# A change to a kernel

A Trainium2 kernel in Tile. Each change is traced through the code before it is run; then its result is given, and at the end why.

## The inputs

From the reference program:

~~~python
kernel_name = 'mk_gnn_preln_d4_gnn_r16_18b6f2'
~~~

The reference program's inputs, by name, type and shape:

~~~text
x: float32 [3125, 128]
src: int32 [100000]
dst: int32 [100000]
edge_attr_16: float32 [100000, 16]
edge_type_8: int32 [100000]
edge_weight: float32 [100000]
L0_gnn_W: float32 [128, 128]
L0_gnn_att_src: float32 [8, 16]
L0_gnn_att_dst: float32 [8, 16]
L0_gnn_bias: float32 [128]
L0_gnn_gamma: float32 [128]
L0_gnn_beta: float32 [128]
L1_gnn_comp1: float32 [8, 8]
L1_gnn_V1: float32 [8, 128, 128]
L1_gnn_bias1: float32 [128]
L1_gnn_comp2: float32 [8, 8]
L1_gnn_V2: float32 [8, 128, 128]
L1_gnn_bias2: float32 [128]
L2_gnn_Wq: float32 [128, 512]
L2_gnn_bq: float32 [512]
L2_gnn_Wk: float32 [128, 512]
L2_gnn_bk: float32 [512]
L2_gnn_Wv: float32 [128, 512]
L2_gnn_bv: float32 [512]
L2_gnn_Wskip: float32 [128, 128]
L2_gnn_bskip: float32 [128]
L2_gnn_Wbeta: float32 [384]
L2_gnn_gn_weight: float32 [128]
L2_gnn_gn_bias: float32 [128]
L2_gnn_gn_mean_scale: float32 [128]
L3_gnn_ee_w1: float32 [16, 128]
L3_gnn_ee_b1: float32 [128]
L3_gnn_ee_g1: float32 [128]
L3_gnn_ee_bb1: float32 [128]
L3_gnn_ee_w2: float32 [128, 128]
L3_gnn_ee_b2: float32 [128]
L3_gnn_mlp_w1: float32 [128, 128]
L3_gnn_mlp_b1: float32 [128]
L3_gnn_mlp_g1: float32 [128]
L3_gnn_mlp_bb1: float32 [128]
L3_gnn_mlp_w2: float32 [128, 128]
L3_gnn_mlp_b2: float32 [128]
L3_gnn_mlp_g2: float32 [128]
L3_gnn_mlp_bb2: float32 [128]
~~~

## The kernel

This version passes the check below.

~~~python
from contextlib import ExitStack
import concourse.bass as bass
import concourse.tile as tile
from concourse import mybir
from concourse._compat import with_exitstack
from concourse.masks import make_identity
F32 = mybir.dt.float32
BF16 = mybir.dt.bfloat16
I32 = mybir.dt.int32
AF = mybir.ActivationFunctionType
OP = mybir.AluOpType
AX = mybir.AxisListType
PSUM = bass.MemoryType.PSUM
DRAM = bass.MemoryType.DRAM
N, B, NB, D = 3125, 125, 25, 128
E, NCK, G = 100000, 800, 8
NG = NCK // G
R, RH = 8, 4
NN = N * N
BIG = 1e30
PIECES = [(i * 500, min(500, N - i * 500)) for i in range(7)]
ROWS = ['L0_gnn_bias', 'L0_gnn_gamma', 'L0_gnn_beta', 'L2_gnn_bskip', 'L2_gnn_gn_weight',
        'L2_gnn_gn_bias', 'L2_gnn_gn_mean_scale', 'L3_gnn_ee_b2']
COLS = ['L1_gnn_bias1', 'L1_gnn_bias2', 'L3_gnn_ee_b1', 'L3_gnn_ee_g1', 'L3_gnn_ee_bb1',
        'L3_gnn_mlp_b1', 'L3_gnn_mlp_g1', 'L3_gnn_mlp_bb1', 'L3_gnn_mlp_b2', 'L3_gnn_mlp_g2',
        'L3_gnn_mlp_bb2']
def ap_of(t, offset, pattern):
    return bass.AP(tensor=t.tensor, offset=t.offset + offset, ap=pattern)
@with_exitstack
def gnn_kernel(ctx: ExitStack, tc: tile.TileContext, a: dict, out: bass.AP, upto=9):
    nc = tc.nc
    V, S, T, Q = nc.vector, nc.scalar, nc.tensor, nc.sync
    const = ctx.enter_context(tc.tile_pool(name="const", bufs=1))
    dram = ctx.enter_context(tc.tile_pool(name="dram", bufs=1, space=DRAM))
    cnt = dram.tile([NN + B, 1], F32, name="cnt")
    wadj = [dram.tile([NN + B, RH], F32, name=f"wadj{i}") for i in range(R // RH)]
    esum = dram.tile([N + B, D], F32, name="esum")
    ident = const.tile([128, 128], F32, name="ident")
    make_identity(nc, ident)
    ones = const.tile([128, 128], F32, name="ones")
    V.memset(ones, 1.0)
    eps5 = const.tile([128, 1], F32, name="eps5")
    V.memset(eps5, 1e-5)
    x = const.tile([B, NB, D], F32, name="x")
    Q.dma_start(x, a['x'].rearrange("(b p) f -> p b f", p=B))
    rows = const.tile([B, len(ROWS), D], F32, name="rows")
    Q.dma_start(rows, ap_of(a['rows'], 0, [[0, B], [D, len(ROWS)], [1, D]]))
    row = {n: rows[:, i, :] for i, n in enumerate(ROWS)}
    cols = const.tile([D, len(COLS)], F32, name="cols")
    Q.dma_start(cols, a['cols'])
    col = {n: cols[:, i:i + 1] for i, n in enumerate(COLS)}
    deg = const.tile([B, NB], F32, name="deg")
    def bcast(v, n=NB):
        return v[:, None, :].to_broadcast([v.shape[0], n, v.shape[1]])
    def scale_shift(p, mean, var, gamma, beta, name):
        sc = p.tile([D, 1], F32, name=name + "_sc")
        S.activation(sc, var, AF.Sqrt, bias=eps5)
        V.reciprocal(sc, sc)
        V.tensor_mul(sc, sc, gamma)
        sh = p.tile([D, 1], F32, name=name + "_sh")
        V.tensor_mul(sh, mean, sc)
        V.tensor_sub(sh, beta, sh)
        return sc, sh
    keep = ExitStack()
    kp = keep.enter_context(tc.tile_pool(name="keep", bufs=1))
    idx_w = kp.tile([B, NCK], I32, name="idx_w")
    vsum = kp.tile([B, NCK, 1 + R], F32, name="vsum")
    with tc.tile_pool(name="g1", bufs=1) as g1, tc.tile_pool(name="g2", bufs=2) as g2:
        src = g1.tile([B, NCK], I32, name="src")
        Q.dma_start(src, a['src_c'])
        dst = g1.tile([B, NCK], I32, name="dst")
        S.dma_start(dst, a['dst_c'])
        typ = g1.tile([B, NCK], I32, name="typ")
        Q.dma_start(typ, a['type_c'])
        wgt = g1.tile([B, NCK], F32, name="wgt")
        S.dma_start(wgt, a['weight_c'])
        ZW, ZR = N, 5
        zero = g1.tile([B, ZW], F32, name="zero")
        V.memset(zero, 0.0)
        def clear(t, width):
            per = NN // B * width
            for i, o in enumerate(range(0, per, ZR * ZW)):
                (Q, S)[i % 2].dma_start(ap_of(t, o, [[per, B], [ZW, ZR], [1, ZW]]),
                                        zero[:, None, :].to_broadcast([B, ZR, ZW]))
            Q.dma_start(ap_of(t, NN * width, [[width, B], [1, width]]), zero[:, :width])
        Q.dma_start(ap_of(esum, 0, [[NB * D, B], [1, N]]), zero)
        S.dma_start(ap_of(esum, N, [[NB * D, B], [1, NB * D - N]]), zero[:, :NB * D - N])
        Q.dma_start(ap_of(esum, N * D, [[D, B], [1, D]]), zero[:, :D])
        clear(cnt, 1)
        def load_attr(q):
            t = g2.tile([128, 4, B], F32, name="attr", bufs=4)
            (Q, S)[q % 2].dma_start(t, a['attr'][:, 4 * q:4 * q + 4, :])
            return t
        w1d = g1.tile([128, G, D], F32, name="w1d")
        V.memset(w1d, 0.0)
        for c in range(G):
            Q.dma_start(w1d[16 * c:16 * (c + 1), c, :], a['L3_gnn_ee_w1'])
        w1n = g1.tile([128, G, D], F32, name="w1n")
        shr = g1.tile([1, G, D], F32, name="shr")
        with tc.tile_pool(name="g_ps0", bufs=4, space=PSUM) as ps0:
            stats = g1.tile([D, NG // 4 * G, 6], F32, name="stats")
            for q in range(NG // 4):
                attr = load_attr(q)
                for c in range(G):
                    u = ps0.tile([D, 4 * B], F32, name="u")
                    T.matmul(u, w1d[:, c, :], attr, start=True, stop=True)
                    V.bn_stats(stats[:, q * G + c, :], u)
            mv = g1.tile([D, 2], F32, name="mv")
            V.bn_aggr(mv, stats.rearrange("p a b -> p (a b)"))
            for t in wadj:
                clear(t, RH)
            mb = g1.tile([D, 1], F32, name="mb")
            V.tensor_add(mb, mv[:, 0:1], col['L3_gnn_ee_b1'])
            sc, sh = scale_shift(g1, mb, mv[:, 1:2], col['L3_gnn_ee_g1'], col['L3_gnn_ee_bb1'], "ee")
            b1s = g1.tile([D, 1], F32, name="b1s")
            V.tensor_mul(b1s, col['L3_gnn_ee_b1'], sc)
            V.tensor_add(sh, sh, b1s)
            pr = ps0.tile([128, 2, D], F32, name="pr", bufs=1)
            T.matmul(pr[:, 0, :], sc.to_broadcast([D, 128]), ident, start=True, stop=True)
            T.matmul(pr[:, 1, :], sh.to_broadcast([D, 128]), ident, start=True, stop=True)
            V.tensor_mul(w1n, w1d, bcast(pr[:, 0, :], G))
            V.tensor_copy(shr, bcast(pr[0:1, 1, :], G))
        trash = g1.tile([B, 2], F32, name="trash")
        nc.gpsimd.iota(trash[:, 0:1], pattern=[[0, 1]], base=NN, channel_multiplier=1,
                       allow_small_or_imprecise_dtypes=True)
        nc.gpsimd.iota(trash[:, 1:2], pattern=[[0, 1]], base=N, channel_multiplier=1,
                       allow_small_or_imprecise_dtypes=True)
        keys = g1.tile([B, 2, NCK], F32, name="keys")
        V.scalar_tensor_tensor(keys[:, 0, :], dst, float(N), src, op0=OP.mult, op1=OP.add)
        V.scalar_tensor_tensor(keys[:, 1, :], src, float(N), dst, op0=OP.mult, op1=OP.add)
        key = [keys[:, 0, :], keys[:, 1, :], dst]
        away = g1.tile([B, 3, NCK], F32, name="away")
        for i, j in ((0, 0), (1, 0), (2, 1)):
            V.tensor_scalar(away[:, i, :], key[i], -1.0, trash[:, j:j + 1], op0=OP.mult, op1=OP.add)
        idx_c = g1.tile([B, NCK], I32, name="idx_c")
        idx_e = g1.tile([B, NCK], I32, name="idx_e")
        V.memset(vsum[:, :, 0:1], 1.0)
        for r in range(R):
            V.scalar_tensor_tensor(vsum[:, :, 1 + r], typ, float(r), wgt, op0=OP.is_equal, op1=OP.mult)
        earlier = g1.tile([B, B], F32, name="earlier")
        V.memset(earlier, 1.0)
        nc.gpsimd.affine_select(earlier, earlier, pattern=[[-1, B]], compare_op=OP.is_gt, fill=0.0,
                                base=0, channel_multiplier=1)
        with tc.tile_pool(name="g_psv", bufs=2, space=PSUM) as psv, \
                tc.tile_pool(name="g_psr", bufs=1, space=PSUM) as psr, \
                tc.tile_pool(name="g_pss", bufs=2, space=PSUM) as pss:
            for g in range(NG):
                if g % 4 == 0:
                    attr = load_attr(g // 4)
                gs = slice(g * G, (g + 1) * G)
                drow = g2.tile([B, G, B], I32, name="drow")
                Q.dma_start(drow, ap_of(a['dst_r'], g * G * B, [[0, B], [1, G * B]]))
                srow = g2.tile([B, G, B], I32, name="srow")
                S.dma_start(srow, ap_of(a['src_r'], g * G * B, [[0, B], [1, G * B]]))
                eqd = g2.tile([B, G, B], F32, name="eqd")
                V.tensor_tensor(eqd, drow, dst[:, gs, None].to_broadcast([B, G, B]), op=OP.is_equal)
                eqk = g2.tile([B, G, B], F32, name="eqk")
                V.tensor_tensor(eqk, srow, src[:, gs, None].to_broadcast([B, G, B]), op=OP.is_equal)
                V.tensor_mul(eqk, eqk, eqd)
                scr = g2.tile([B, G, B], F32, name="scr", bufs=1)
                rep = g2.tile([B, 2, G], F32, name="rep")
                for i, eq in enumerate((eqk, eqd)):
                    V.tensor_mul(scr, eq, bcast(earlier, G))
                    V.tensor_reduce(rep[:, i, :], scr, axis=AX.X, op=OP.add)
                V.tensor_scalar(rep, rep, 1.0, None, op0=OP.min)
                for i, (idx, k) in enumerate(((idx_c, 0), (idx_w, 0), (idx_e, 1))):
                    t = g2.tile([B, G], F32, name="t_idx")
                    V.tensor_mul(t, rep[:, k, :], away[:, i, gs])
                    V.tensor_add(idx[:, gs], t, key[i][:, gs])
                pv = psv.tile([B, G, 1 + R], F32, name="pv")
                for c in range(G):
                    T.matmul(pv[:, c, :], eqk[:, c, :], vsum[:, g * G + c, :], start=True, stop=True)
                V.tensor_copy(vsum[:, gs, :], pv)
                pe = psr.tile([B, 2, 4, D], F32, name="pe")
                for h in range(2):
                    T.matmul(pe[:, h], attr[:, g % 4, :], w1n[:, 4 * h:4 * h + 4, :], start=True, stop=False)
                    T.matmul(pe[:, h], ones[0:1, :B], shr[:, 4 * h:4 * h + 4, :], start=False, stop=True)
                enc = g2.tile([B, G, D], F32, name="enc")
                S.activation(enc, pe.rearrange("p h c d -> p (h c) d"), AF.Relu)
                pq = pss.tile([B, 2, 4, D], F32, name="pq")
                for c in range(G):
                    T.matmul(pq[:, c // 4, c % 4, :], eqd[:, c, :], enc[:, c, :], start=True, stop=True)
                es = g2.tile([B, G, D], F32, name="es")
                S.copy(es, pq.rearrange("p h c d -> p (h c) d"))
                for c in range(G):
                    k = g * G + c
                    nc.gpsimd.indirect_dma_start(
                        out=cnt, out_offset=bass.IndirectOffsetOnAxis(ap=idx_c[:, k:k + 1], axis=0),
                        in_=vsum[:, k, 0:1], in_offset=None, compute_op=OP.add)
                    nc.gpsimd.indirect_dma_start(
                        out=esum, out_offset=bass.IndirectOffsetOnAxis(ap=idx_e[:, k:k + 1], axis=0),
                        in_=es[:, c, :], in_offset=None, compute_op=OP.add)
    for k in range(NCK):
        for i, t in enumerate(wadj):
            nc.gpsimd.indirect_dma_start(
                out=t, out_offset=bass.IndirectOffsetOnAxis(ap=idx_w[:, k:k + 1], axis=0),
                in_=vsum[:, k, 1 + RH * i:1 + RH * (i + 1)], in_offset=None, compute_op=OP.add)
    cnt_rows = ap_of(cnt, 0, [[N, N], [1, N]])
    wadj_rows = [ap_of(t, 0, [[N * RH, N], [RH, N], [1, RH]]) for t in wadj]
    def to_feature_major(dstT, srcN, ps, name):
        for o, w in PIECES:
            p = ps.tile([D, 4, B], F32, name=name)
            for j in range(w // B):
                T.transpose(p[:, j, :], srcN[:, o // B + j, :], ident[:B, :B])
            S.copy(dstT[:, o:o + w], p.rearrange("p a b -> p (a b)")[:, :w])
    def to_node_major(srcT, ps, use):
        for o, w in PIECES:
            p = ps.tile([B, 4, D], F32, name="tn")
            for j in range(w // B):
                T.transpose(p[:, j, :], srcT[:, o + j * B:o + (j + 1) * B], ident)
            use(o // B, w // B, p)
    def layer_norm_relu(pool, ps, name):
        h = pool.tile([B, NB, D], F32, name=name)
        st = pool.tile([B, NB, 6], F32, name=name + "_st")
        mv = pool.tile([B, NB, 2], F32, name=name + "_mv")
        for b in range(NB):
            V.bn_stats(st[:, b, :], x[:, b, :])
            V.bn_aggr(mv[:, b, :], st[:, b, :])
        rs = pool.tile([B, NB], F32, name=name + "_rs")
        S.activation(rs, mv[:, :, 1], AF.Sqrt, bias=eps5[:B])
        V.reciprocal(rs, rs)
        for b in range(NB):
            V.tensor_scalar(h[:, b, :], x[:, b, :], mv[:, b, 0:1], rs[:, b:b + 1], op0=OP.subtract,
                            op1=OP.mult)
        V.tensor_scalar(h, h, 0.0, None, op0=OP.max)
        hT = pool.tile([D, N], F32, name=name + "T")
        to_feature_major(hT, h, ps, "tp")
        return h, hT
    def node_mean(ps, srcN, dst_row):
        p = ps.tile([B, D], F32, name="nm")
        for b in range(NB):
            T.matmul(p, ones[:B, :B], srcN[:, b, :], start=(b == 0), stop=(b == NB - 1))
        V.tensor_scalar(dst_row, p, 1.0 / N, None, op0=OP.mult)
    def attend(pools, b, c_t, p_t, bias, scale, v_of, width):
        work, small, ps_t, ps_o = pools
        S.activation(p_t, p_t, AF.Exp, bias=bias, scale=scale)
        den = small.tile([B, 1], F32, name="den")
        V.scalar_tensor_tensor(p_t, p_t, 1.0, c_t, op0=OP.mult, op1=OP.mult, accum_out=den)
        V.tensor_scalar(den, den, 1e-16, None, op0=OP.add)
        rden = small.tile([B, 1], F32, name="rden")
        V.reciprocal(rden, den)
        return over_sources((work, ps_t, ps_o), p_t, v_of, width), rden
    def over_sources(pools, p_t, v_of, width):
        work, ps_t, ps_o = pools
        pT = work.tile([B, NB, B], F32, name="pT", bufs=2)
        for i, (o, w) in enumerate(PIECES):
            n, k = w // B, o // B
            p = ps_t.tile([B, 4, B], F32, name="ptr")
            for j in range(n):
                T.transpose(p[:, j, :], p_t[:, o + j * B:o + (j + 1) * B], ident[:B, :B])
            if i % 7 == 3:
                V.tensor_copy(pT[:, k:k + n, :], p[:, :n, :])
            else:
                S.copy(pT[:, k:k + n, :], p[:, :n, :])
        po = ps_o.tile([B, D], F32, name="po")
        for k in range(NB):
            T.matmul(po[:, :width], pT[:, k, :], v_of(k), start=(k == 0), stop=(k == NB - 1))
        return po[:, :width]
    def store(t):
        Q.dma_start(out.rearrange("(b p) f -> p b f", p=B), t)
    if upto == 0:
        store(x)
        return
    with tc.tile_pool(name="l0", bufs=1) as l0:
        xl = l0.tile([B, NB, D], F32, name="xl")
        xo = l0.tile([B, NB, D], F32, name="xo")
        adst = l0.tile([B, NB, 8], F32, name="adst")
        xlT = l0.tile([D, N], F32, name="xlT")
        a8 = l0.tile([D, 2, 8], F32, name="a8")
        with tc.tile_pool(name="l0a", bufs=1) as l0a, \
                tc.tile_pool(name="l0a_ps", bufs=2, space=PSUM) as ps:
            h, hT = layer_norm_relu(l0a, ps, "h0")
            V.tensor_add(x, x, h)
            w = l0a.tile([D, D], F32, name="w0")
            Q.dma_start(w, a['L0_gnn_W'])
            att = l0a.tile([D, 2], F32, name="att")
            Q.dma_start(att, a['att'])
            V.tensor_copy(a8, att[:, :, None].to_broadcast([D, 2, 8]))
            nc.gpsimd.affine_select(a8, a8, pattern=[[0, 2], [-16, 8]], compare_op=OP.is_ge, fill=0.0,
                                    base=0, channel_multiplier=1)
            nc.gpsimd.affine_select(a8, a8, pattern=[[0, 2], [16, 8]], compare_op=OP.is_ge, fill=0.0,
                                    base=15, channel_multiplier=-1)
            for o, wd in PIECES:
                p = ps.tile([D, 500], F32, name="pxT")
                T.matmul(p[:, :wd], w, hT[:, o:o + wd], start=True, stop=True)
                S.copy(xlT[:, o:o + wd], p[:, :wd])
                n = wd // B
                p = ps.tile([B, 4, D], F32, name="pxl")
                for j in range(n):
                    T.matmul(p[:, j, :], hT[:, o + j * B:o + (j + 1) * B], w, start=True, stop=True)
                V.tensor_copy(xl[:, o // B:o // B + n, :], p[:, :n, :])
            p = ps.tile([B, NB, 8], F32, name="pad")
            for b in range(NB):
                T.matmul(p[:, b, :], xlT[:, b * B:(b + 1) * B], a8[:, 1, :], start=True, stop=True)
            V.tensor_copy(adst, p)
        with tc.tile_pool(name="l0w", bufs=2) as work, tc.tile_pool(name="l0s", bufs=4) as small, \
                tc.tile_pool(name="l0_pt", bufs=3, space=PSUM) as ps_t, \
                tc.tile_pool(name="l0_po", bufs=2, space=PSUM) as ps_o, \
                tc.tile_pool(name="l0_pa", bufs=2, space=PSUM) as ps_a:
            for heads in ((0, 1, 2), (3, 4, 5), (6, 7)):
                asb = work.tile([B, 3, N], F32, name="asb", bufs=1)
                for i, hd in enumerate(heads):
                    for o, wd in PIECES:
                        p = ps_a.tile([B, 500], F32, name="pa")
                        T.matmul(p[:, :wd], a8[:, 0, hd:hd + 1].to_broadcast([D, B]),
                                 xlT[:, o:o + wd], start=True, stop=True)
                        S.copy(asb[:, i, o:o + wd], p[:, :wd])
                for b in range(NB):
                    c_t = work.tile([B, N], F32, name="c_t")
                    Q.dma_start(c_t, cnt_rows[b * B:(b + 1) * B, :])
                    if heads[0] == 0:
                        V.tensor_reduce(deg[:, b:b + 1], c_t, axis=AX.X, op=OP.add)
                    neg = work.tile([B, N], BF16, name="neg", bufs=1)
                    V.tensor_scalar(neg, c_t, 0.0, -BIG, op0=OP.is_equal, op1=OP.mult)
                    for i, hd in enumerate(heads):
                        p_t = work.tile([B, N], F32, name="p_t")
                        S.activation(p_t, asb[:, i, :], AF.Identity, bias=adst[:, b, hd:hd + 1])
                        V.scalar_tensor_tensor(p_t, p_t, 0.2, p_t, op0=OP.mult, op1=OP.max)
                        m = small.tile([B, 1], F32, name="m")
                        V.tensor_tensor_reduce(p_t, p_t, neg, scale=1.0, scalar=-3e38, op0=OP.add,
                                               op1=OP.max, accum_out=m)
                        V.tensor_scalar(m, m, -1.0, None, op0=OP.mult)
                        po, rden = attend((work, small, ps_t, ps_o), b, c_t, p_t, m, 1.0,
                                          lambda k: xl[:, k, 16 * hd:16 * hd + 16], 16)
                        V.tensor_scalar(xo[:, b, 16 * hd:16 * hd + 16], po, rden, None, op0=OP.mult)
        with tc.tile_pool(name="l0b", bufs=1) as l0b, \
                tc.tile_pool(name="l0b_ps", bufs=2, space=PSUM) as ps:
            sq = l0b.tile([B, NB, D], F32, name="sq")
            mean = l0b.tile([B, D], F32, name="mean")
            sc = l0b.tile([B, D], F32, name="sc")
            V.tensor_add(xo, xo, bcast(row['L0_gnn_bias']))
            node_mean(ps, xo, mean)
            V.tensor_sub(xo, xo, bcast(mean))
            S.activation(sq, xo, AF.Square)
            node_mean(ps, sq, sc)
            S.activation(sc, sc, AF.Sqrt, bias=eps5[:B])
            V.reciprocal(sc, sc)
            V.tensor_mul(sc, sc, row['L0_gnn_gamma'])
            V.tensor_mul(xo, xo, bcast(sc))
            V.tensor_add(xo, xo, bcast(row['L0_gnn_beta']))
            V.scalar_tensor_tensor(x, xo, 0.0, x, op0=OP.max, op1=OP.add)
    if upto == 1:
        store(x)
        keep.close()
        return
    keep.close()
    with tc.tile_pool(name="l1", bufs=1) as l1:
        hT = l1.tile([D, N], F32, name="h1T")
        with tc.tile_pool(name="l1a", bufs=1) as l1a, \
                tc.tile_pool(name="l1a_ps", bufs=2, space=PSUM) as ps:
            _, t_ = layer_norm_relu(l1a, ps, "h1")
            S.copy(hT, t_)
        comp = l1.tile([D, 2, R * R], F32, name="comp")
        Q.dma_start(comp, ap_of(a['comp'], 0, [[0, D], [1, 2 * R * R]]))
        with tc.tile_pool(name="l1w", bufs=1) as wp, tc.tile_pool(name="l1t", bufs=6) as tp, \
                tc.tile_pool(name="l1_ph", bufs=2, space=PSUM) as ps_h, \
                tc.tile_pool(name="l1_po", bufs=2, space=PSUM) as ps_o, \
                tc.tile_pool(name="l1_tn", bufs=2, space=PSUM) as ps_n:
            for li in range(2):
                vb = wp.tile([D, R, D], F32, name="vb")
                Q.dma_start(vb, a[f'L1_gnn_V{li + 1}'].rearrange("b i o -> i b o"))
                wr = wp.tile([D, R, D], F32, name="wr")
                for r in range(R):
                    for b in range(R):
                        cf = comp[:, li, r * R + b:r * R + b + 1]
                        if b == 0:
                            V.tensor_scalar(wr[:, r, :], vb[:, b, :], cf, None, op0=OP.mult)
                        else:
                            V.scalar_tensor_tensor(wr[:, r, :], vb[:, b, :], cf, wr[:, r, :],
                                                   op0=OP.mult, op1=OP.add)
                hr = wp.tile([B, NB, R, D], F32, name="hr")
                for b in range(NB):
                    for i in range(2):
                        p = ps_h.tile([B, 4, D], F32, name="ph")
                        T.matmul(p, hT[:, b * B:(b + 1) * B], wr[:, 4 * i:4 * i + 4, :], start=True,
                                 stop=True)
                        if i:
                            V.tensor_copy(hr[:, b, 4 * i:4 * i + 4, :], p)
                        else:
                            S.copy(hr[:, b, 4 * i:4 * i + 4, :], p)
                for o, w in PIECES:
                    po = ps_o.tile([D, 500], F32, name="po1")
                    for b in range(NB):
                        for i, t in enumerate(wadj_rows):
                            at = tp.tile([B, 500, RH], F32, name="at")
                            (Q, S)[i].dma_start(at[:, :w, :], t[b * B:(b + 1) * B, o:o + w, :])
                            for r in range(RH):
                                T.matmul(po[:, :w], hr[:, b, RH * i + r, :], at[:, :w, r],
                                         start=(b == 0 and i == 0 and r == 0),
                                         stop=(b == NB - 1 and i == 1 and r == RH - 1))
                    S.activation(hT[:, o:o + w], po[:, :w], AF.Identity if li else AF.Relu,
                                 bias=col[f'L1_gnn_bias{li + 1}'])
            def add(b, n, p):
                V.tensor_add(x[:, b:b + n, :], x[:, b:b + n, :], p[:, :n, :])
            to_node_major(hT, ps_n, add)
    if upto == 2:
        store(x)
        return
    with tc.tile_pool(name="l2", bufs=1) as l2:
        with tc.tile_pool(name="l2_ps", bufs=1, space=PSUM) as ps:
            h, hT = layer_norm_relu(l2, ps, "h2")
        acc = l2.tile([B, NB, D], F32, name="acc")
        ww = l2.tile([D, 3, 512], F32, name="ww")
        for i, n in enumerate("qkv"):
            Q.dma_start(ww[:, i, :], a[f'L2_gnn_W{n}'])
        bqk = l2.tile([D, 2, 4], F32, name="bqk")
        Q.dma_start(bqk, a['bqk'])
        bv = l2.tile([B, 512], F32, name="bv")
        Q.dma_start(bv, ap_of(a['L2_gnn_bv'], 0, [[0, B], [1, 512]]))
        scale = 1.0 / 128 ** 0.5
        with tc.tile_pool(name="l2h", bufs=1) as hp, tc.tile_pool(name="l2w", bufs=2) as work, \
                tc.tile_pool(name="l2s", bufs=4) as small, \
                tc.tile_pool(name="l2_pq", bufs=2, space=PSUM) as ps_q, \
                tc.tile_pool(name="l2_pt", bufs=2, space=PSUM) as ps_t, \
                tc.tile_pool(name="l2_po", bufs=2, space=PSUM) as ps_o:
            for hd in range(4):
                hs = slice(hd * D, (hd + 1) * D)
                qkT = hp.tile([D, 2, N], F32, name="qkT")
                vn = hp.tile([B, NB, D], F32, name="vn")
                for o, w in PIECES:
                    p = ps_q.tile([D, 2, 512], F32, name="pq2")
                    for i in range(2):
                        T.matmul(p[:, i, :w], ww[:, i, hs], hT[:, o:o + w], start=True, stop=True)
                        S.activation(qkT[:, i, o:o + w], p[:, i, :w], AF.Identity, bias=bqk[:, i, hd:hd + 1])
                    n = w // B
                    p = ps_t.tile([B, 4, D], F32, name="ptr")
                    for j in range(n):
                        T.matmul(p[:, j, :], hT[:, o + j * B:o + (j + 1) * B], ww[:, 2, hs], start=True,
                                 stop=True)
                    V.tensor_tensor(vn[:, o // B:o // B + n, :], p[:, :n, :], bcast(bv[:, hs], n), op=OP.add)
                for b in range(NB):
                    c_t = work.tile([B, N], F32, name="c_t")
                    Q.dma_start(c_t, cnt_rows[b * B:(b + 1) * B, :])
                    neg = work.tile([B, N], BF16, name="neg", bufs=1)
                    V.tensor_scalar(neg, c_t, 0.0, -BIG, op0=OP.is_equal, op1=OP.mult)
                    p_t = work.tile([B, N], F32, name="p_t")
                    m4 = small.tile([B, 4], F32, name="m4")
                    for i, o in enumerate(range(0, N, 1000)):
                        w = min(1000, N - o)
                        sub = [(o + j, min(500, w - j)) for j in range(0, w, 500)]
                        p = ps_q.tile([D, 2, 512], F32, name="pq2")
                        for j, (oo, wd) in enumerate(sub):
                            T.matmul(p[:B, j, :wd], qkT[:, 0, b * B:(b + 1) * B], qkT[:, 1, oo:oo + wd],
                                     start=True, stop=True)
                        n, wd = len(sub), sub[0][1]
                        V.tensor_tensor_reduce(
                            p_t[:, o:o + w].rearrange("p (a b) -> p a b", a=n), p[:B, :n, :wd],
                            neg[:, o:o + w].rearrange("p (a b) -> p a b", a=n), scale=1.0, scalar=-3e38,
                            op0=OP.add, op1=OP.max, accum_out=m4[:, i:i + 1])
                    m = small.tile([B, 1], F32, name="m")
                    V.tensor_reduce(m, m4, axis=AX.X, op=OP.max)
                    V.tensor_scalar(m, m, -scale, None, op0=OP.mult)
                    po, rden = attend((work, small, ps_t, ps_o), b, c_t, p_t, m, scale,
                                      lambda k: vn[:, k, :], D)
                    V.tensor_scalar(rden, rden, 0.25, None, op0=OP.mult)
                    if hd == 0:
                        V.tensor_scalar(acc[:, b, :], po, rden, None, op0=OP.mult)
                    else:
                        V.scalar_tensor_tensor(acc[:, b, :], po, rden, acc[:, b, :], op0=OP.mult, op1=OP.add)
        with tc.tile_pool(name="l2b", bufs=1) as l2b, \
                tc.tile_pool(name="l2b_ps", bufs=2, space=PSUM) as ps:
            wsk = l2b.tile([D, D], F32, name="wsk")
            Q.dma_start(wsk, a['L2_gnn_Wskip'])
            wb = l2b.tile([B, 3, D], F32, name="wb")
            Q.dma_start(wb, ap_of(a['L2_gnn_Wbeta'], 0, [[0, B], [D, 3], [1, D]]))
            skip = l2b.tile([B, NB, D], F32, name="skip")
            for o, w in PIECES:
                n = w // B
                p = ps.tile([B, 4, D], F32, name="psk")
                for j in range(n):
                    T.matmul(p[:, j, :], hT[:, o + j * B:o + (j + 1) * B], wsk, start=True, stop=True)
                V.tensor_tensor(skip[:, o // B:o // B + n, :], p[:, :n, :], bcast(row['L2_gnn_bskip'], n),
                                op=OP.add)
            diff = l2b.tile([B, NB, D], F32, name="diff")
            V.tensor_sub(diff, acc, skip)
            t0 = l2b.tile([B, NB, D], F32, name="t0")
            t1 = l2b.tile([B, NB, D], F32, name="t1")
            V.tensor_mul(t0, acc, bcast(wb[:, 0, :]))
            V.tensor_mul(t1, skip, bcast(wb[:, 1, :]))
            V.tensor_add(t0, t0, t1)
            V.tensor_mul(t1, diff, bcast(wb[:, 2, :]))
            V.tensor_add(t0, t0, t1)
            gate = l2b.tile([B, NB], F32, name="gate")
            V.tensor_reduce(gate, t0, axis=AX.X, op=OP.add)
            S.activation(gate, gate, AF.Sigmoid)
            one_less = l2b.tile([B, NB], F32, name="one_less")
            V.tensor_scalar(one_less, gate, -1.0, 1.0, op0=OP.mult, op1=OP.add)
            V.tensor_mul(t0, skip, gate[:, :, None].to_broadcast([B, NB, D]))
            V.tensor_mul(t1, acc, one_less[:, :, None].to_broadcast([B, NB, D]))
            V.tensor_add(t0, t0, t1)
            mean = l2b.tile([B, D], F32, name="mean2")
            node_mean(ps, t0, mean)
            V.tensor_mul(mean, mean, row['L2_gnn_gn_mean_scale'])
            V.tensor_sub(t0, t0, bcast(mean))
            S.activation(t1, t0, AF.Square)
            sc = l2b.tile([B, D], F32, name="sc2")
            node_mean(ps, t1, sc)
            S.activation(sc, sc, AF.Sqrt, bias=eps5[:B])
            V.reciprocal(sc, sc)
            V.tensor_mul(sc, sc, row['L2_gnn_gn_weight'])
            V.tensor_mul(t0, t0, bcast(sc))
            V.tensor_add(t0, t0, bcast(row['L2_gnn_gn_bias']))
            S.activation(t0, t0, AF.Gelu)
            V.tensor_add(t0, t0, h)
            V.tensor_add(x, x, t0)
    if upto == 3:
        store(x)
        return
    with tc.tile_pool(name="l3", bufs=1) as l3:
        h3 = l3.tile([B, NB, D], F32, name="hk3")
        zT = l3.tile([D, N], F32, name="zT")
        with tc.tile_pool(name="l3a", bufs=1) as l3a, \
                tc.tile_pool(name="l3a_ps", bufs=2, space=PSUM) as ps:
            h, _ = layer_norm_relu(l3a, ps, "h3")
            r_t = l3a.tile([B, NB, D], F32, name="r_t")
            Q.dma_start(r_t, ap_of(esum, 0, [[D, B], [B * D, NB], [1, D]]))
            rT = l3a.tile([D, N], F32, name="rT")
            to_feature_major(rT, r_t, ps, "tp")
            w2 = l3a.tile([D, D], F32, name="w2")
            Q.dma_start(w2, a['L3_gnn_ee_w2'])
            for b in range(NB):
                V.scalar_tensor_tensor(h3[:, b, :], row['L3_gnn_ee_b2'], deg[:, b:b + 1], h[:, b, :],
                                       op0=OP.mult, op1=OP.add)
            for o, w in PIECES:
                n, k = w // B, o // B
                p = ps.tile([B, 4, D], F32, name="pe2")
                for j in range(n):
                    T.matmul(p[:, j, :], rT[:, o + j * B:o + (j + 1) * B], w2, start=True, stop=True)
                V.tensor_add(h3[:, k:k + n, :], h3[:, k:k + n, :], p[:, :n, :])
        with tc.tile_pool(name="l3z", bufs=1) as l3z, tc.tile_pool(name="l3w", bufs=2) as work, \
                tc.tile_pool(name="l3_pt", bufs=3, space=PSUM) as ps_t, \
                tc.tile_pool(name="l3_po", bufs=2, space=PSUM) as ps_o:
            z = l3z.tile([B, NB, D], F32, name="z")
            for b in range(NB):
                c_t = work.tile([B, N], F32, name="c_t")
                Q.dma_start(c_t, cnt_rows[b * B:(b + 1) * B, :])
                po = over_sources((work, ps_t, ps_o), c_t, lambda k: h3[:, k, :], D)
                V.tensor_add(z[:, b, :], h3[:, b, :], po)
            to_feature_major(zT, z, ps_t, "ptz")
        with tc.tile_pool(name="l3b", bufs=1) as l3b, \
                tc.tile_pool(name="l3b_ps", bufs=3, space=PSUM) as ps:
            for i in (1, 2):
                w = l3b.tile([D, D], F32, name=f"mw{i}")
                Q.dma_start(w, a[f'L3_gnn_mlp_w{i}'])
                u = l3b.tile([D, N], F32, name=f"u{i}")
                st = l3b.tile([D, len(PIECES), 6], F32, name=f"st{i}")
                for k, (o, wd) in enumerate(PIECES):
                    p = ps.tile([D, 500], F32, name="pm")
                    T.matmul(p[:, :wd], w, zT[:, o:o + wd], start=True, stop=True)
                    S.activation(u[:, o:o + wd], p[:, :wd], AF.Identity, bias=col[f'L3_gnn_mlp_b{i}'])
                    V.bn_stats(st[:, k, :], u[:, o:o + wd])
                mv = l3b.tile([D, 2], F32, name=f"mv{i}")
                V.bn_aggr(mv, st.rearrange("p a b -> p (a b)"))
                sc, sh = scale_shift(l3b, mv[:, 0:1], mv[:, 1:2], col[f'L3_gnn_mlp_g{i}'],
                                     col[f'L3_gnn_mlp_bb{i}'], f"m{i}")
                S.activation(zT, u, AF.Relu, bias=sh, scale=sc)
            def add_store(b, n, p):
                V.tensor_add(x[:, b:b + n, :], x[:, b:b + n, :], p[:, :n, :])
                Q.dma_start(out.rearrange("(b p) f -> p b f", p=B)[:, b:b + n, :], x[:, b:b + n, :])
            to_node_major(zT, ps, add_store)
def layout(v):
    import numpy as np
    v = {k: np.asarray(u) for k, u in v.items()}
    own = ['x', 'L0_gnn_W', 'L1_gnn_V1', 'L1_gnn_V2', 'L2_gnn_Wq', 'L2_gnn_Wk', 'L2_gnn_Wv', 'L2_gnn_bv',
           'L2_gnn_Wskip', 'L2_gnn_Wbeta', 'L3_gnn_ee_w1', 'L3_gnn_ee_w2', 'L3_gnn_mlp_w1', 'L3_gnn_mlp_w2']
    a = {n: v[n] for n in own}
    for n, k in (('src', 'src'), ('dst', 'dst'), ('type', 'edge_type_8'), ('weight', 'edge_weight')):
        a[n + '_c'] = v[k].reshape(B, NCK)
    for n in ('src', 'dst'):
        a[n + '_r'] = v[n].reshape(B, NCK).T
    a['attr'] = v['edge_attr_16'].reshape(B, NG, G, 16).transpose(2, 3, 1, 0).reshape(128, NG, B)
    a['rows'] = np.stack([v[n] for n in ROWS])
    a['cols'] = np.stack([v[n] for n in COLS], axis=1)
    a['att'] = np.stack([v['L0_gnn_att_src'].reshape(-1), v['L0_gnn_att_dst'].reshape(-1)], axis=1)
    a['comp'] = np.stack([v['L1_gnn_comp1'], v['L1_gnn_comp2']])
    a['bqk'] = np.stack([v['L2_gnn_bq'].reshape(4, D).T, v['L2_gnn_bk'].reshape(4, D).T], axis=1)
    return {n: np.ascontiguousarray(u) for n, u in a.items()}
def kernel(**inputs):
    import concourse.bacc as _bacc
    from concourse.bass_utils import run_bass_kernel_spmd as _run
    nc = _bacc.Bacc("TRN2", target_bir_lowering=False, num_devices=1)
    arrays, aps = {}, {}
    for name, u in layout(inputs).items():
        arrays[f"in_{name}"] = u
        aps[name] = nc.dram_tensor(f"in_{name}", u.shape, mybir.dt.from_np(u.dtype), kind="ExternalInput").ap()
    out = nc.dram_tensor("out_0", (N, D), F32, kind="ExternalOutput").ap()
    with tile.TileContext(nc) as tc:
        gnn_kernel(tc, aps, out, **UPTO)
    r = _run(nc, [arrays], core_ids=[0])
    return r.results[0]["out_0"]
UPTO = {}
~~~

## The check

Each version is built for the chip and then run in the instruction-level simulator with its race detector on. The run must end, and the outputs must be finite and agree with the reference within bounds. A version can fail by a data race, a semaphore race, a deadlock, NaN or inf, wrong values, a read of memory that it has not written, or a refusal by the build. The simulator fills memory that was never written with NaN and refuses most reads of bytes that still belong to an earlier tile. Tile gives a tile its slot at its first write; tiles of one tag take their slots in the order in which the code first writes them, while other ready work may be reordered; a deadlock over slots is found when the kernel is built.

## Change 1, to the kernel above

~~~diff
--- before.py
+++ after.py
@@ -50,6 +50,14 @@
     Q.dma_start(cols, a['cols'])
     col = {n: cols[:, i:i + 1] for i, n in enumerate(COLS)}
     deg = const.tile([B, NB], F32, name="deg")
+    a8 = const.tile([D, 2, 8], F32, name="a8")
+    att = const.tile([D, 2], F32, name="att")
+    Q.dma_start(att, a['att'])
+    V.tensor_copy(a8, att[:, :, None].to_broadcast([D, 2, 8]))
+    nc.gpsimd.affine_select(a8, a8, pattern=[[0, 2], [-16, 8]], compare_op=OP.is_ge, fill=0.0,
+                            base=0, channel_multiplier=1)
+    nc.gpsimd.affine_select(a8, a8, pattern=[[0, 2], [16, 8]], compare_op=OP.is_ge, fill=0.0,
+                            base=15, channel_multiplier=-1)
     def bcast(v, n=NB):
         return v[:, None, :].to_broadcast([v.shape[0], n, v.shape[1]])
     def scale_shift(p, mean, var, gamma, beta, name):
@@ -79,14 +87,17 @@
         V.memset(zero, 0.0)
         def clear(t, width):
             per = NN // B * width
+            Q.dma_start(ap_of(t, NN * width, [[width, B], [1, width]]), zero[:, :width])
             for i, o in enumerate(range(0, per, ZR * ZW)):
                 (Q, S)[i % 2].dma_start(ap_of(t, o, [[per, B], [ZW, ZR], [1, ZW]]),
                                         zero[:, None, :].to_broadcast([B, ZR, ZW]))
-            Q.dma_start(ap_of(t, NN * width, [[width, B], [1, width]]), zero[:, :width])
+                yield
         Q.dma_start(ap_of(esum, 0, [[NB * D, B], [1, N]]), zero)
         S.dma_start(ap_of(esum, N, [[NB * D, B], [1, NB * D - N]]), zero[:, :NB * D - N])
         Q.dma_start(ap_of(esum, N * D, [[D, B], [1, D]]), zero[:, :D])
-        clear(cnt, 1)
+        for _ in clear(cnt, 1):
+            pass
+        later = (_ for t in wadj for _ in clear(t, RH))
         def load_attr(q):
             t = g2.tile([128, 4, B], F32, name="attr", bufs=4)
             (Q, S)[q % 2].dma_start(t, a['attr'][:, 4 * q:4 * q + 4, :])
@@ -107,8 +118,6 @@
                     V.bn_stats(stats[:, q * G + c, :], u)
             mv = g1.tile([D, 2], F32, name="mv")
             V.bn_aggr(mv, stats.rearrange("p a b -> p (a b)"))
-            for t in wadj:
-                clear(t, RH)
             mb = g1.tile([D, 1], F32, name="mb")
             V.tensor_add(mb, mv[:, 0:1], col['L3_gnn_ee_b1'])
             sc, sh = scale_shift(g1, mb, mv[:, 1:2], col['L3_gnn_ee_g1'], col['L3_gnn_ee_bb1'], "ee")
@@ -152,6 +161,7 @@
                 Q.dma_start(drow, ap_of(a['dst_r'], g * G * B, [[0, B], [1, G * B]]))
                 srow = g2.tile([B, G, B], I32, name="srow")
                 S.dma_start(srow, ap_of(a['src_r'], g * G * B, [[0, B], [1, G * B]]))
+                next(later, None)
                 eqd = g2.tile([B, G, B], F32, name="eqd")
                 V.tensor_tensor(eqd, drow, dst[:, gs, None].to_broadcast([B, G, B]), op=OP.is_equal)
                 eqk = g2.tile([B, G, B], F32, name="eqk")
@@ -231,7 +241,7 @@
         for b in range(NB):
             T.matmul(p, ones[:B, :B], srcN[:, b, :], start=(b == 0), stop=(b == NB - 1))
         V.tensor_scalar(dst_row, p, 1.0 / N, None, op0=OP.mult)
-    def attend(pools, b, c_t, p_t, bias, scale, v_of, width):
+    def attend(pools, c_t, p_t, bias, scale, v_of, width):
         work, small, ps_t, ps_o = pools
         S.activation(p_t, p_t, AF.Exp, bias=bias, scale=scale)
         den = small.tile([B, 1], F32, name="den")
@@ -266,20 +276,12 @@
         xo = l0.tile([B, NB, D], F32, name="xo")
         adst = l0.tile([B, NB, 8], F32, name="adst")
         xlT = l0.tile([D, N], F32, name="xlT")
-        a8 = l0.tile([D, 2, 8], F32, name="a8")
         with tc.tile_pool(name="l0a", bufs=1) as l0a, \
                 tc.tile_pool(name="l0a_ps", bufs=2, space=PSUM) as ps:
             h, hT = layer_norm_relu(l0a, ps, "h0")
             V.tensor_add(x, x, h)
             w = l0a.tile([D, D], F32, name="w0")
             Q.dma_start(w, a['L0_gnn_W'])
-            att = l0a.tile([D, 2], F32, name="att")
-            Q.dma_start(att, a['att'])
-            V.tensor_copy(a8, att[:, :, None].to_broadcast([D, 2, 8]))
-            nc.gpsimd.affine_select(a8, a8, pattern=[[0, 2], [-16, 8]], compare_op=OP.is_ge, fill=0.0,
-                                    base=0, channel_multiplier=1)
-            nc.gpsimd.affine_select(a8, a8, pattern=[[0, 2], [16, 8]], compare_op=OP.is_ge, fill=0.0,
-                                    base=15, channel_multiplier=-1)
             for o, wd in PIECES:
                 p = ps.tile([D, 500], F32, name="pxT")
                 T.matmul(p[:, :wd], w, hT[:, o:o + wd], start=True, stop=True)
@@ -297,8 +299,13 @@
                 tc.tile_pool(name="l0_pt", bufs=3, space=PSUM) as ps_t, \
                 tc.tile_pool(name="l0_po", bufs=2, space=PSUM) as ps_o, \
                 tc.tile_pool(name="l0_pa", bufs=2, space=PSUM) as ps_a:
-            for heads in ((0, 1, 2), (3, 4, 5), (6, 7)):
-                asb = work.tile([B, 3, N], F32, name="asb", bufs=1)
+            def finish(b, hd, c_t, p_t, m):
+                po, rden = attend((work, small, ps_t, ps_o), c_t, p_t, m, 1.0,
+                                  lambda k: xl[:, k, 16 * hd:16 * hd + 16], 16)
+                V.tensor_scalar(xo[:, b, 16 * hd:16 * hd + 16], po, rden, None, op0=OP.mult)
+            behind = None
+            for heads in ((0, 1), (2, 3), (4, 5), (6, 7)):
+                asb = work.tile([B, 2, N], F32, name="asb", bufs=1)
                 for i, hd in enumerate(heads):
                     for o, wd in PIECES:
                         p = ps_a.tile([B, 500], F32, name="pa")
@@ -313,16 +320,17 @@
                     neg = work.tile([B, N], BF16, name="neg", bufs=1)
                     V.tensor_scalar(neg, c_t, 0.0, -BIG, op0=OP.is_equal, op1=OP.mult)
                     for i, hd in enumerate(heads):
-                        p_t = work.tile([B, N], F32, name="p_t")
+                        p_t = work.tile([B, N], F32, name="p_t", bufs=3)
                         S.activation(p_t, asb[:, i, :], AF.Identity, bias=adst[:, b, hd:hd + 1])
                         V.scalar_tensor_tensor(p_t, p_t, 0.2, p_t, op0=OP.mult, op1=OP.max)
                         m = small.tile([B, 1], F32, name="m")
                         V.tensor_tensor_reduce(p_t, p_t, neg, scale=1.0, scalar=-3e38, op0=OP.add,
                                                op1=OP.max, accum_out=m)
                         V.tensor_scalar(m, m, -1.0, None, op0=OP.mult)
-                        po, rden = attend((work, small, ps_t, ps_o), b, c_t, p_t, m, 1.0,
-                                          lambda k: xl[:, k, 16 * hd:16 * hd + 16], 16)
-                        V.tensor_scalar(xo[:, b, 16 * hd:16 * hd + 16], po, rden, None, op0=OP.mult)
+                        if behind:
+                            finish(*behind)
+                        behind = b, hd, c_t, p_t, m
+            finish(*behind)
         with tc.tile_pool(name="l0b", bufs=1) as l0b, \
                 tc.tile_pool(name="l0b_ps", bufs=2, space=PSUM) as ps:
             sq = l0b.tile([B, NB, D], F32, name="sq")
@@ -413,6 +421,15 @@
                 tc.tile_pool(name="l2_pq", bufs=2, space=PSUM) as ps_q, \
                 tc.tile_pool(name="l2_pt", bufs=2, space=PSUM) as ps_t, \
                 tc.tile_pool(name="l2_po", bufs=2, space=PSUM) as ps_o:
+            def finish(b, hd, vn, c_t, p_t, m):
+                po, rden = attend((work, small, ps_t, ps_o), c_t, p_t, m, scale,
+                                  lambda k: vn[:, k, :], D)
+                V.tensor_scalar(rden, rden, 0.25, None, op0=OP.mult)
+                if hd == 0:
+                    V.tensor_scalar(acc[:, b, :], po, rden, None, op0=OP.mult)
+                else:
+                    V.scalar_tensor_tensor(acc[:, b, :], po, rden, acc[:, b, :], op0=OP.mult, op1=OP.add)
+            behind = None
             for hd in range(4):
                 hs = slice(hd * D, (hd + 1) * D)
                 qkT = hp.tile([D, 2, N], F32, name="qkT")
@@ -450,13 +467,10 @@
                     m = small.tile([B, 1], F32, name="m")
                     V.tensor_reduce(m, m4, axis=AX.X, op=OP.max)
                     V.tensor_scalar(m, m, -scale, None, op0=OP.mult)
-                    po, rden = attend((work, small, ps_t, ps_o), b, c_t, p_t, m, scale,
-                                      lambda k: vn[:, k, :], D)
-                    V.tensor_scalar(rden, rden, 0.25, None, op0=OP.mult)
-                    if hd == 0:
-                        V.tensor_scalar(acc[:, b, :], po, rden, None, op0=OP.mult)
-                    else:
-                        V.scalar_tensor_tensor(acc[:, b, :], po, rden, acc[:, b, :], op0=OP.mult, op1=OP.add)
+                    if behind:
+                        finish(*behind)
+                    behind = b, hd, vn, c_t, p_t, m
+            finish(*behind)
         with tc.tile_pool(name="l2b", bufs=1) as l2b, \
                 tc.tile_pool(name="l2b_ps", bufs=2, space=PSUM) as ps:
             wsk = l2b.tile([D, D], F32, name="wsk")
~~~

### Trace

1. The hunks in order.
 - `a8` and `att` move from pools `l0`/`l0a` to `const`, with the DMA, the copy and two `affine_select`s.
 - `clear` becomes a generator, with the trash-row DMA first. `cnt` is drained at once. `later` chains the clears of both `wadj` tensors, and the block that cleared them after `bn_aggr` goes.
 - `next(later, None)` is added to the `g` loop.
 - `attend` loses its parameter `b`.
 - L0: groups of two heads, `asb` becomes [B, 2, N], `p_t` gets `bufs=3`, and `finish` runs one step behind through `behind`.
 - L2: the same one-step delay. `behind` carries `vn`, `c_t`, `p_t` and `m`; tags touched include `vn`, `ptr`, `p_t`, `c_t`, `m`, `po`.

2. The `a8` move. `att` is [D, 2], filled by `Q.dma_start(att, a['att'])` before the copy. The selects and operands are unchanged, GpSimd works in SBUF only, and `layout` still supplies `a['att']`. L0 reads `a8[:, 0, ...]` and `a8[:, 1, :]` under the same name, and `const` outlives both. `const` grows by 72 bytes plus padding per partition, too small to sum. Closed.

3. The clear counts. Do 100 trips drain `later`? For `wadj`, `per = NN // B * width` = 78125 * 4 = 312500, in steps of `ZR * ZW` = 15625: 20 chunks per tensor, 40 for two. NG = 100 trips pull all 40 by g = 39; trip 40 exhausts the generator and later trips take the default `None`. Each chunk's DMA stands before its `yield`, so the last is issued. The trash-row DMA is issued with the first chunk of its tensor. `cnt` has 78125 / 15625 = 5 chunks, all drained by `for _ in clear(cnt, 1): pass`.

4. Is `zero` alive, and are the clears ordered before the scatters? `zero` is a `g1` tile written by `V.memset(zero, 0.0)`, and the trips run inside the `g1` block. Scatters into `wadj` come in the `for k in range(NCK)` loop after that block, so every clear precedes them in the code. `wadj` are tiles of the DRAM pool, so the write-after-write dependencies are tracked and waited on. The scatters in the `g` loop touch only `cnt` and `esum`, cleared beforehand. Closed.

5. `attend` without `b`: the body never used it, and both call sites now pass `(…, c_t, p_t, m, …)`. The lambdas in `finish` bind its own `hd` and `vn` parameters and run inside the call, so no late binding occurs.

6. L0 slots. First trips: (b=0, hd=0) writes c_t#0, neg#0, p_t#0, m#0 and finishes nothing. (0, 1) writes p_t#1 and then finishes (0, 0). (1, 0) writes c_t#1 and p_t#2 and then finishes (0, 1), reading c_t#0 and p_t#1. (1, 1) writes p_t#3 in the slot of p_t#0, whose last reader is the finish of (0, 0), two trips earlier. c_t#2 takes the slot of c_t#0, last read by the finish in (1, 0), already issued. `m` has four slots and at most two are live. `neg` has one slot, but its readers are the `tensor_tensor_reduce`s, which are not delayed.

7. L0 group change. After (24, 1) the pending item is that one. The next `asb` is written before its finish. Does that finish read `asb`? No: it reads `c_t`, `p_t`, `m` and `xl`; the last `asb` read was the `AF.Identity` activation, already issued. `xl` is written once for the phase. The `pa` tiles are in their own pool and drain into `asb`. After the last group `finish(*behind)` covers (24, 7), so every column of `xo` is written. Bytes: `asb` drops by 12500 and the third `p_t` adds 12500. L0 closes.

8. L2, slots within one head. p_t has 2 slots: b=1 writes p_t#1 and then finishes b=0; b=2 reuses the slot of p_t#0, whose last reader is already in the code. c_t behaves the same; `m` and `m4` have 4. At b=12 the picture repeats: one pending item, one new. `acc` for `hd == 0` is written before any later head adds to it, since finishes run in order.

9. L2 at the head change. What does the pending finish read that the next head rewrites? `behind = b, hd, vn, c_t, p_t, m` carries `vn`, from `hp`, opened with `tc.tile_pool(name="l2h", bufs=1)`. So `vn` has one slot. The pending item after hd=0 is (24, 0), with vn#0. At hd=1 the code makes vn#1 and fills it in the `PIECES` loop by `V.tensor_tensor(vn[:, o // B:o // B + n, :], p[:, :n, :], ...)`. Only later, at b=0 of hd=1, does `finish(*behind)` issue the matmuls `T.matmul(po[:, :width], pT[:, k, :], v_of(k), ...)` that read vn#0.

10. vn#1 gets its slot at its first write, which needs vn#0 released, and that release depends on all accessors of vn#0, including the matmuls of the delayed finish. Could the scheduler pull that finish ahead? Its exp and multiply are ready, since p_t#24, c_t#24 and m#24 exist. Its transposes write `p = ps_t.tile([B, 4, B], F32, name="ptr")`, in pool `l2_pt` with `bufs=2`.

11. The projection of hd=1 uses the same tag in the same pool: `p = ps_t.tile([B, 4, D], F32, name="ptr")`, seven tiles, one per piece, before the finish's seven. Tiles of one tag are first written in code order, so all seven projection tiles must get slots before the first transpose tile of the finish. Of the seven, the first takes one slot and waits for its evacuation into vn#1; the second takes the other slot and waits likewise. The third finds no free slot.

12. The cycle: vn#1's first write waits for the release of vn#0; that waits for the finish's matmuls; those need `pT`, hence the finish's `ptr` tiles; those stand behind projection tiles 3 to 7; those wait for a `ptr` slot held by tiles 1 and 2; those wait for the evacuation into vn#1. No reordering of ready work breaks it, because nothing in the ring is ready. Does hd=0 escape? Yes, at hd=0 `behind` is None and vn#0 finds its slot free; the cycle first appears at hd=1.

13. Does `qkT`, also one slot, share the fault? Its last readers are the score matmuls of b=24, already issued before hd=1 begins. It closes.

14. Weighing. The clears, the `a8` move and the L0 pipeline hold. The L2 pipeline keeps a reader of the single-slot `vn` behind the next head's first write, and shared `ptr` slots stop the finish from running early. Stale data is not the outcome, since the release counts the late readers. A deadlock over slots is found while the kernel is built, so it is met before any simulation. The forecast is a deadlock.

Verdict before the run: it deadlocks (chance of passing: 3 in 100).

### Result

The version deadlocked.

~~~text
DeadlockException: Deadlock detected!
Tile vn_40022 (needed by I-40033, InstTensorTensor from kernel.py::447) is waiting for a slot of tag 'vn' (without tag= or offset=, a tile's tag is its name) of pool 'l2h' (bufs=1); all of that tag's slots are held by vn_37570.
Tile ptr_40050 (needed by I-40051, InstMatmult from kernel.py::445) is waiting for a slot of tag 'ptr' (without tag= or offset=, a tile's tag is its name) of pool 'l2_pt' (bufs=2); all of that tag's slots are held by ptr_40028, ptr_40039.
Tile p_t_40199 (needed by I-40204, InstCustomDveAnt from kernel.py::463) is waiting for a slot of tag 'p_t' (without tag= or offset=, a tile's tag is its name) of pool 'l2w' (bufs=2); all of that tag's slots are held by p_t_39927, p_t_40101.
Tile pq2_40209 (needed by I-40210, InstMatmult from kernel.py::460) is waiting for a slot of tag 'pq2' (without tag= or offset=, a tile's tag is its name) of pool 'l2_pq' (bufs=2); all of that tag's slots are held by pq2_40201, pq2_40205.
Tile c_t_40391 (needed by I-40392, InstDMACopy from kernel.py::450) is waiting for a slot of tag 'c_t' (without tag= or offset=, a tile's tag is its name) of pool 'l2w' (bufs=2); all of that tag's slots are held by c_t_40195, c_t_40293.
Tile neg_40295 (needed by I-40296, InstTensorScalarPtr from kernel.py::452) is waiting for a slot of tag 'neg' (without tag= or offset=, a tile's tag is its name) of pool 'l2w' (bufs=1); all of that tag's slots are held by neg_40197.
If the tiles on a line above must be live at the same time, raise bufs= for their tag or give some of them another tag.
  line 601, in kernel: with tile.TileContext(nc) as tc:
~~~

## Trying a fix

Steps 9 to 12 found this fault. vn_40022, for line 447, waits on the one 'vn' slot held by vn_37570; ptr_40050, for line 445, waits on ptr_40028 and ptr_40039. A second 'vn' slot cuts the ring and keeps the delay across heads.

~~~diff
--- before.py
+++ after.py
@@ -434,5 +434,5 @@
                 hs = slice(hd * D, (hd + 1) * D)
                 qkT = hp.tile([D, 2, N], F32, name="qkT")
-                vn = hp.tile([B, NB, D], F32, name="vn")
+                vn = hp.tile([B, NB, D], F32, name="vn", bufs=2)
                 for o, w in PIECES:
                     p = ps_q.tile([D, 2, 512], F32, name="pq2")
~~~

At hd=1 `vn` takes the free slot, so the projection drains its `ptr` tiles and the delayed finish follows. At hd=2 the reused slot's last reader already stands earlier in the code. The slot costs 12800 bytes per partition: L2 goes from about 184500 to 197300, under L0's peak of about 207900 and the roughly 212992 usable. PSUM stays at eight banks. Padding or a hidden fault elsewhere remains a small risk. Chance of passing: 94 in 100.

The patched version passed the check.

The patched version passes, so the second `vn` slot cures the fault for the check; it was not run on a chip. It adds no order and keeps the delay across heads, giving up 12800 bytes per partition. The build fitted, but the run prints no space totals, so the forecast's sums stay unmeasured. No other place needs mending: `qkT` keeps one slot because no delayed reader touches it.

## Why change 1 failed

The deciding rule comes from the check's text: tiles of one tag are first written in code order, so a delayed reader's `ptr` tiles cannot pass those of the next head's projection. Before the change `attend` ran inside each `b` trip, so all readers of the old `vn` and their `ptr` tiles preceded the next head.

On a chip. The build stops while the instructions are being ordered, so no program exists and nothing reaches a chip.

The trace in hindsight. The forecast of a deadlock was right, and steps 9 to 12 decided it. Recounted and holding: 20 chunks per `wadj` tensor, 40 trips of 100, 12500 bytes freed and 12500 added in L0, seven `ptr` tiles per projection. Step 10's claim that the exp and multiply can run early fits the message: the `c_t` slots are held by c_t_40195 and c_t_40293, likely of later trips, so the earlier `c_t` was released. The patched version keeps the same clears, `a8` move and L0 pipeline and passes, which supports steps 2 to 8 together; no run tested those hunks alone.

To carry over. When a consumer is delayed by one trip across an outer loop, check each tile it carries that the outer loop reallocates with fewer slots than the copies that must be live at once (here `bufs=1` for two), and whether its own tiles share a tag with the outer loop's prologue that must write the new copy.
